# A change to a kernel

A Trainium2 kernel in raw Bass. Each change is traced through the code before it is run; then its result is given, and at the end why.

## The inputs

From the reference program:

~~~python
kernel_name = 'mk_seq_preln_d2_jaxref_r8_7bec94'
~~~

The reference program's inputs, by name, type and shape:

~~~text
L0_attn_hidden_states: float32 [2, 512, 256]
L0_attn_k_cache: float32 [2, 512, 16, 16]
L0_attn_v_cache: float32 [2, 512, 16, 16]
L0_attn_cos: float32 [2, 512, 16]
L0_attn_sin: float32 [2, 512, 16]
L0_attn_Wq: float32 [256, 256]
L0_attn_Wk: float32 [256, 256]
L0_attn_Wv: float32 [256, 256]
L0_attn_Wo: float32 [256, 256]
L0_attn_Wg: float32 [256, 256]
L0_attn_Wb: float32 [256, 16]
L0_attn_conv_wq: float32 [256, 4]
L0_attn_conv_wk: float32 [256, 4]
L0_attn_conv_wv: float32 [256, 4]
L0_attn_norm_w: float32 [16]
L0_ffn_gate_w: float32 [8, 256]
L0_ffn_expert_fc1: float32 [8, 176, 256]
L0_ffn_expert_fc2: float32 [8, 176, 256]
L0_ffn_expert_proj: float32 [8, 256, 176]
L0_ffn_shared_fc1: float32 [704, 256]
L0_ffn_shared_fc2: float32 [704, 256]
L0_ffn_shared_proj: float32 [256, 704]
L0_ffn_shared_gate_w: float32 [1, 256]
L1_attn_Wqkv: float32 [256, 2560]
L1_attn_Wo: float32 [2048, 256]
L1_ffn_gate_w: float32 [16, 256]
L1_ffn_w_gate: float32 [16, 176, 256]
L1_ffn_w_up: float32 [16, 176, 256]
L1_ffn_w_down: float32 [16, 256, 176]
~~~

## The kernel

This version passes the check below. Parts that the changes do not touch are left out, as marked.

~~~python
from contextlib import ExitStack
import numpy as np
import concourse.bass as bass
from concourse import mybir
P = 128
BATCH, SEQ, DIM = 2, 512, 256
TOK = BATCH * SEQ
NT = TOK // P
KD = DIM // P
HALF = TOK // 2
EPS = 1e-5
H0, D0, CONV = 16, 16, 4
CH = 16
NCH = SEQ // CH
HH = P // D0
# ... lines 16 to 41 left out
    def by(self, instruction, k=1):
        self.n += k
        return instruction.then_inc(self.sem, k)
def build(nc, io):
    ctx = ExitStack()
    with ctx:
# ... lines 48 to 51 left out
        bank = [ctx.enter_context(nc.psum_tensor(f"bank{i}", [P, 512], F32)) for i in range(8)]
# ... lines 53 to 55 left out
        ident = sb("ident", [P, P])
# ... lines 57 to 84 left out
        class Norm:
# ... lines 86 to 103 left out
            def act(self, act):
                for half in range(2):
                    tiles = slice(half * 4, half * 4 + 4)
                    act.wait_ge(ln_mv.sem, 4 * half + 4)
                    nc.scalar.activation(std[:, tiles], mv[:, tiles, 1], ACT.Sqrt, bias=eps_ln[:]).then_inc(ln_std, 1)
                for q in range(2 * KD):
                    half, k = q // KD, q % KD
                    act.wait_ge(ln_tp, q + 1)
                    nc.scalar.copy(xnT[:, k, half * HALF:(half + 1) * HALF], bank[q][:]).then_inc(ln_xT, 1)
            def pe(self, pe):
                for q in range(2 * KD):
                    half, k = q // KD, q % KD
                    pe.wait_ge(ln_xn, 4 * (half + 1))
                    for j in range(4):
                        mm = nc.tensor.transpose(bank[q][:, j * P:(j + 1) * P],
                                                 xn[:, half * 4 + j, k * P:(k + 1) * P], ident[:])
                    mm.then_inc(ln_tp, 1)
        norm = Norm()
        rest = make_rest(nc, io, sem, sb, arena, bank, dict(
            x_sb=x_sb, xn=xn, xnT=xnT, ident=ident, causal_t=causal_t, stats=stats, mv=mv, std=std, rstd=rstd,
            eps_ln=eps_ln, warm=warm, rw=rw, tri=tri, w0=w0, s_xres=s_xres, s_const=s_const, n_const=n_const,
            ln_st=ln_st, ln_mv=ln_mv, ln_rs=ln_rs, ln_std=ln_std, ln_xn=ln_xn, ln_tp=ln_tp, ln_xT=ln_xT))
        attn0 = make_attn0(nc, io, sem, sb, arena, bank, rest, dict(
            warm=warm, xnT=xnT, xn=xn, ident=ident, headmask=headmask, w0=w0, wo0=wo0, conv_w=conv_w, norm_w=norm_w,
# ... lines 128 to 131 left out
        def _(sp):
            for j in range(2):
                sp.dma_start(x_sb[:, 2 * j:2 * j + 2, :], io["x"][:, 2 * j:2 * j + 2, :]).then_inc(s_x[j].sem, 16)
            sp.dma_start(ident[:], io["ident"]).then_inc(s_id.sem, 16)
# ... lines 136 to 153 left out
        def _(act):
            act.wait_ge(s_eps, 2)
            nc.scalar.activation(warm[:, 1:2], warm[:, 0:1], ACT.Sqrt)
# ... lines 157 to 170 left out
def make_rest(nc, io, sem, sb, arena, bank, g):
    warm, spare = g["warm"], iter(range(2, 10))
    x_sb, xn, xnT, ident, causal_t, stats, mv, std, rstd, eps_ln, rw, tri, w0 = (
        g[n] for n in ("x_sb", "xn", "xnT", "ident", "causal_t", "stats", "mv", "std", "rstd", "eps_ln", "rw", "tri", "w0"))
# ... lines 175 to 189 left out
    qr, rt, ru, on, oT = (at(16912 + SEQ * i, SEQ) for i in range(5))
# ... lines 191 to 319 left out
    class Rest:
# ... lines 321 to 328 left out
        def ln_std(self, act, e):
            sl = 2 * (e % 4)
            act.wait_ge(ln_mv.sem, NT + 2 * e + 2)
            nc.scalar.activation(std[:, sl:sl + 2], mv[:, sl:sl + 2, 1], ACT.Sqrt, bias=eps_ln[:]).then_inc(ln_std, 1)
# ... lines 333 to 342 left out
        def ln_turn(self, pe, e):
            pe.wait_ge(ln_xn, NT + 2 * e + 2)
            for k in range(KD):
                for i, n in enumerate(LN[e]):
                    mm = nc.tensor.transpose(LN_BANK[e][:, (2 * k + i) * P:(2 * k + i + 1) * P],
                                             xn[:, n, k * P:(k + 1) * P], ident[:])
            mm.then_inc(ln_tp, 1)
        def ln_evac(self, act, e):
# ... lines 351 to 358 left out
            nc.scalar.copy(dst, src).then_inc(ln_xT, 1)
# ... lines 360 to 372 left out
        def route_a(self, dve, r):
# ... lines 374 to 378 left out
            nc.vector.tensor_tensor(c.lg[:], ps, c.sm[:, 0, :].unsqueeze(2).to_broadcast([P, 4, E]),
# ... lines 380 to 388 left out
        def route_b1(self, dve, r):
# ... lines 390 to 394 left out
            step(dve, nc.vector.tensor_tensor(c.ex[:], c.ex[:], c.sm[:, 1, :].unsqueeze(2).to_broadcast([P, 4, E]), ALU.mult))
            p_i = c.ex.unsqueeze(3).to_broadcast([P, 4, E, E])
            p_j = c.ex.unsqueeze(2).to_broadcast([P, 4, E, E])
            step(dve, nc.vector.tensor_tensor(c.gt[:], p_j, p_i, ALU.is_gt))
            step(dve, nc.vector.tensor_tensor(c.eq[:], p_j, p_i, ALU.is_equal))
        def route_b2(self, dve, r):
# ... lines 401 to 403 left out
            step(dve, nc.vector.tensor_tensor(eqf, eqf, tri[s][:].unsqueeze(1).to_broadcast([P, 4, E * E]), ALU.mult))
# ... lines 405 to 420 left out
        def cw_turn(self, pe, r):
            s, _, bk = RT[r]
            pe.wait_ge(s_cw, r - 1)
            for l in range(4):
                mm = nc.tensor.transpose(bk[0:MOE_GATES[s], l * P:(l + 1) * P], scr[r].cw[:, l, :], ident[:])
            mm.then_inc(s_ct, 1)
        def cw_evac(self, act, r):
            s, _, bk = RT[r]
            act.wait_ge(s_ct, r - 1)
            nc.scalar.copy(cwT[0:MOE_GATES[s], r % 2, :], bk[0:MOE_GATES[s], :]).then_inc(s_cwT, 1)
        def places(self, pe, r):
# ... lines 432 to 440 left out
            for l in range(3):
                mm = nc.tensor.matmul(bk[:, o + E * (l + 1):o + 32].rearrange("p (t e) -> p t e", e=E), ones[:],
                                      dp.mk[:, r, l:l + 1, :].to_broadcast([P, 3 - l, E]),
                                      start=False, stop=(r == 0 and l == 2), skip_group_check=True)
            if r == 1:
                mm = nc.tensor.matmul(bk[:, o:o + 32].rearrange("p (t e) -> p t e", e=E), ones[:],
                                      dp.mks[:, 0:1, :].to_broadcast([P, 4, E]), start=False, stop=True, skip_group_check=True)
# ... lines 448 to 451 left out
        def place_read(self, dve, r):
            dve.wait_ge(s_pf, r + 1)
            ps = bank[7][:, 32 * r:32 * r + 32].rearrange("p (t e) -> p t e", e=8)
            nc.vector.tensor_tensor(dp.pos[:, r, :, :], ps, c_base[:].unsqueeze(1).to_broadcast([P, 4, 8]),
# ... lines 456 to 472 left out
        def block_table(self, dve):
            E, step = MOE[0][0], self.step
            bc = lambda a: a.unsqueeze(1).to_broadcast([P, E, E])
            step(dve, nc.vector.tensor_tensor(dp.over, bank[7][:, 64:64 + E].unsqueeze(2).to_broadcast([P, E, E]), bc(c_edge[:]),
# ... lines 477 to 481 left out
            row = c_row[:].unsqueeze(2).to_broadcast([P, NB, E])
            step(dve, nc.vector.tensor_tensor(dp.ge, row, dp.ce.unsqueeze(1).to_broadcast([P, NB, E]), ALU.is_ge))
            step(dve, nc.vector.tensor_reduce(dp.ej, dp.ge, AX.X, ALU.add))
            step(dve, nc.vector.tensor_tensor(dp.ge, dp.ge, dp.nb.unsqueeze(1).to_broadcast([P, NB, E]), ALU.mult))
# ... lines 486 to 491 left out
        def place_back(self, dve):
# ... lines 493 to 496 left out
            step(dve, nc.vector.tensor_tensor(v(dp.gp), v(dp.pos), dp.dl.unsqueeze(1).to_broadcast([P, 8, E]), ALU.add))
# ... lines 498 to 505 left out
        def block_turn(self, pe, j):
# ... lines 507 to 511 left out
            for k in range(KD):
                mm = nc.tensor.transpose(b_x[:, k * P:(k + 1) * P], xg[:, j % 3, k * P:(k + 1) * P], ident[:])
# ... lines 514 to 528 left out
        def block_hidden(self, pe, j):
# ... lines 530 to 534 left out
            for q in range(2):
                mm = nc.tensor.transpose(b_h[0:HB, q * P:(q + 1) * P], bh[:, j % 2, q * HB:(q + 1) * HB], ident[:])
# ... lines 537 to 547 left out
        def block_x(self, act, j):
# ... lines 549 to 551 left out
            nc.scalar.copy(xgT[:, j % 2, :, :], b_x[:, 0:DIM].rearrange("p (k n) -> p k n", k=KD)).then_inc(s_bxe, 1)
# ... lines 553 to 557 left out
        def block_y(self, act, j):
# ... lines 559 to 561 left out
            nc.scalar.copy(yo[:, j % 3, :], b_yb[:, 0:DIM]).then_inc(s_bye, 1)
# ... lines 563 to 609 left out
        def load_cb(self, sp, M):
# ... lines 611 to 614 left out
            for a, b, e in pieces[M]:
                src = cw_dram[2 * s + half, e:e + 1, c0:c0 + n].to_broadcast([b - a, n])
# ... lines 617 to 621 left out
        def sp(self, sp, attn0):
            sp.wait_ge(attn0.s_ft, 8)
# ... lines 624 to 627 left out
            zeros = attn0.zeros.unsqueeze(1).to_broadcast([P, 13, DIM])
# ... lines 629 to 690 left out
        def pool(self, pool):
# ... lines 692 to 717 left out
            for n in range(NH):
                pool.wait_ge(s_ex, n + 1)
                for o, gap in ((0, 512), (P_OFF[3], P)):
                    blocks = pr[:, o:o + 2 * gap].rearrange("p (a n) -> p a n", a=2)[:, :, 0:P]
                    nc.gpsimd.tensor_tensor(blocks, blocks, causal_t[:].unsqueeze(1).to_broadcast([P, 2, P]),
# ... lines 723 to 827 left out
        def turn(self, pe, n):
            for pair in range(2):
                pe.wait_ge(s_on, n * 2 + 1 + pair)
                for t in range(2):
                    o = (pair * 2 + t) * P
                    mm = nc.tensor.transpose(b_o[pair][:, t * P:(t + 1) * P], on[:, o:o + P], ident[:])
# ... lines 834 to 985 left out
        def v_evac(self, act, grp, src):
            act.wait_ge(s_v, grp + 1)
            nc.scalar.copy(v[:, grp, :, 0:DH], src[:].rearrange("p (k d) -> p k d", k=KT)).then_inc(s_ve, 1)
        def act(self, act, attn0):
            attn0.act_std(act, 3)
            self.ln_std(act, 2)
            for M in range(F0B):
                self.silu(act, M)
                if M == 1:
                    attn0.act_turn(act, 3)
                    self.ready(ACT.Sqrt)
# ... lines 997 to 1018 left out
            for M in range(F0B + 1, F0END):
                self.silu(act, M)
                if M == F0END - 4:
                    self.ready(ACT.Sqrt)
                    self.ln_std(act, 4)
                if M == F0END - 3:
                    self.ready(ACT.Sqrt)
# ... lines 1026 to 1091 left out
        def rotate(self, dve, name, src, dst):
# ... lines 1093 to 1095 left out
            nc.vector.tensor_tensor(rt[0:hd, :], src[hd:P, :], sinT[hd:P, :], ALU.mult).then_inc(s_rot, 1)
            nc.vector.tensor_tensor(rt[hd:P, :], src[0:hd, :], sinT[0:hd, :], ALU.mult).then_inc(s_rot, 1)
            nc.vector.tensor_tensor(ru, src[:], cosT, ALU.mult).then_inc(s_rot, 1)
            dve.wait_ge(s_rot, 3 * r + 3)
            nc.vector.tensor_tensor(dst, rt, ru, ALU.add).then_inc(s_qr, 1)
# ... lines 1101 to 1106 left out
        def dve(self, dve, attn0):
# ... lines 1108 to 1168 left out
            for n in range(NH):
# ... lines 1170 to 1186 left out
                for pair in range(2):
# ... lines 1188 to 1191 left out
                    nc.vector.tensor_tensor(on[:, pair * 2 * P:(pair + 1) * 2 * P].rearrange("p (t d) -> p t d", t=2),
                                            o[:, :, 0:DH],
                                            rc[:, 2 * pair:2 * pair + 2].unsqueeze(2).to_broadcast([P, 2, DH]),
# ... lines 1195 to 1248 left out
def make_attn0(nc, io, sem, sb, arena, bank, rest, g):
    xnT, xn, ident, headmask, w0, wo0, conv_w, norm_w = (
        g[n] for n in ("xnT", "xn", "ident", "headmask", "w0", "wo0", "conv_w", "norm_w"))
# ... lines 1252 to 1256 left out
    rt = at(0, 4096).rearrange("p (n h x) -> p n h x", n=NT, h=H0)
# ... lines 1258 to 1261 left out
    XO = 10240 + 2 * XYW
    comp = at(XO, 4096).rearrange("p (y j u) -> p y j u", y=2, j=CH)
    kc = at(XO + 4096, 2048).rearrange("p (a t) -> p a t", a=KD)
    vc = at(XO + 6144, 2048).rearrange("p (a t) -> p a t", a=KD)
    ftc = at(XO + 4096, 4096).rearrange("p (u y r) -> p u y r", u=P, y=2)
# ... lines 1267 to 1272 left out
    aul = at(XO + 14372, 2048).rearrange("p (j c i) -> p j c i", j=CH, c=8)
    pul = at(XO + 8192, 2048).rearrange("p (j c i) -> p j c i", j=CH, c=8)
    ful = [at(XO + 14372 + 2048 * (1 + y), 2048).rearrange("p (r c j) -> p r c j", r=CH, c=8) for y in range(2)]
# ... lines 1276 to 1283 left out
    hdiag = sb("hdiag", [P, 4, D0])
# ... lines 1285 to 1288 left out
    beta = sb("beta", [P, P])
    kn = sb("kn", [P, P])
    rkn = w0f[:, 1280:1408]
    warm = g["warm"]
    wn = sb("wn", [P, P])
    wz = sb("wz", [P, P])
# ... lines 1295 to 1302 left out
    hmc = lambda h: headmask[:, h * D0:h * D0 + 1]
    hm8 = headmask[:].rearrange("p (h x) -> p h x", x=D0)[:, :, 0]
# ... lines 1305 to 1311 left out
    s_siv = sem("a0_siv")
# ... lines 1313 to 1318 left out
    s_w = sem("a0_w")
    s_wt = sem("a0_wt")
    s_wul = sem("a0_wul")
    s_srk = sem("a0_srk")
# ... lines 1323 to 1328 left out
    s_ua = sem("a0_ua")
    s_uz = sem("a0_uz")
    s_el = sem("a0_el")
    s_qz = sem("a0_qz")
    s_qx = sem("a0_qx")
    s_kt = sem("a0_kt")
    s_rk = sem("a0_rk")
    s_vt = sem("a0_vt")
    s_rv = sem("a0_rv")
    s_kqm = sem("a0_kqm")
    s_kqe = sem("a0_kqe")
    s_g = sem("a0_g")
    s_ge = sem("a0_ge")
    s_ft = sem("a0_ft")
    s_fta = sem("a0_fta")
    s_sda = sem("a0_sda")
    s_sdd = sem("a0_sdd")
    s_sdp = sem("a0_sdp")
    s_xy = sem("a0_xy")
    s_xya = sem("a0_xya")
    s_xyd = sem("a0_xyd")
    s_sz = sem("a0_sz")
    s_seed = sem("a0_seed")
    s_sh = [sem(f"a0_sh{h}") for h in range(2)]
    s_uo = [sem(f"a0_uo{h}") for h in range(2)]
    s_uba = [sem(f"a0_uba{h}") for h in range(2)]
    s_ubd = [sem(f"a0_ubd{h}") for h in range(2)]
    s_su = [sem(f"a0_su{h}") for h in range(2)]
    s_oe = [sem(f"a0_oe{h}") for h in range(2)]
    s_fsq = sem("a0_fsq")
    s_fss = sem("a0_fss")
    s_fsd = sem("a0_fsd")
    s_fri = sem("a0_fri")
    s_fy = sem("a0_fy")
    s_ftt = sem("a0_ftt")
    s_fte = sem("a0_fte")
    s_fo = sem("a0_fo")
    s_one = sem("a0_one")
# ... lines 1367 to 1373 stand in the diff
    b_ft = (bank[4], bank[5], bank[7])
    early = bank[0:4]
    def fi_of(i):
        t, b, hh = i // 4, i // 2 % 2, i % 2
        return t, b, hh
    def xy_bank(i):
        return b_xy if i >= 4 else early[i]
    def xy_at(c, q):
        u, v, e = c // 4 % 2, c // 2 % 2, c % 2
        o = c // 8 % 2 * XYW + v * 2112 + u * 1056 + e * 512 + q * P
        return xyf[:, o:o + P]
    def place_c(c):
        return c // 2 % 2 * 4 + c // 4 * 2 + c % 2
    def xy_to(i, y, v):
        t, b, hh = fi_of(i)
        o = t % 2 * XYW + v * 2112 + 2 * hh * P + b * 64 + 32 * (y ^ v)
        return bass.AP(xyf.tensor, xyf.offset + o, [list(xyf.ap[0]), [P, 2], [528, 4], [1, CH]])
    def xy_x(i):
        t, b, hh = fi_of(i)
        o = t % 2 * XYW + 2 * hh * P + b * 64
        return bass.AP(xyf.tensor, xyf.offset + o, [list(xyf.ap[0]), [P, 2], [2112 + 32, 2], [528, 4], [1, CH]])
    def xy_from(i, y):
        return xy_bank(i)[:].rearrange("p (q y v c i) -> p q y v c i", q=2, y=2, v=2, c=4)[:, :, y, :, :, :]
    el_t, el_z, el_n = {}, {}, 0
    for m in range(CH + 2):
        el_n += (m < CH - 1) + (1 <= m - 2)
        if m < CH - 1:
            el_n += 1
            el_t[m] = el_n
        if 1 <= m - 2:
            el_n += 1
            el_z[m - 2] = el_n
    class Attn0:
        def __init__(self):
            self.s_ft, self.s_xy, self.s_xyd, self.s_sh, self.s_oe = s_ft, s_xy, s_xyd, s_sh, s_oe
            self.s_sz, self.zeros = s_sz, place[:].rearrange("p h x -> p (h x)")
        def sp(self, sp):
            sp.wait_ge(s_qz, 1)
            sp.wait_ge(s_siq, KD)
            for q in range(4):
                for j in range(4):
                    o = q % 2 * 64 + j * D0
                    sp.dma_start(qx[32 * j:32 * j + D0, q, :], qc[o:o + D0, q // 2, :]).then_inc(s_qx, 16)
        def pe(self, pe):
# ... lines 1418 to 1434 left out
            def betas():
                for n in range(NT):
                    for k in range(KD):
                        mm = nc.tensor.matmul(bank[0][:, n * H0:(n + 1) * H0], xnT[:, k, n * P:(n + 1) * P],
                                              w0[:, B_, k, ::D0], start=(k == 0), stop=(k == KD - 1),
                                              skip_group_check=True)
                mm.then_inc(s_b, 1)
            def sums(src, ready, dst, done):
                for a in range(KD):
                    pe.wait_ge(ready, a + 1)
                    for n in range(NT):
                        mm = nc.tensor.matmul(dst[:, n * H0 + a * 8:n * H0 + a * 8 + 8], src[:, a, n * P:(n + 1) * P],
# ... lines 1447 to 1458 left out
                        pe.wait_ge(s_pe, 12)
                    for y, src in enumerate((kc, qc)):
                        for r in range(4):
                            o = b * SEQ + t * P + (r if y == 0 else r % 2 * 2 + r // 2) * 32
                            mm = nc.tensor.matmul(bank[4 + gi % 4][r * 32:(r + 1) * 32, y * 256:(y + 1) * 256],
                                                  src[:, a, o:o + 32],
                                                  kbd[e % 3][:, b, 2 * r:2 * r + 2, :, :].rearrange("p c h j -> p (c h j)"),
                                                  start=True, stop=True, skip_group_check=True)
                    mm.then_inc(s_gr, 1)
            def turn_k(i):
                for j in range(4):
                    m = 4 * i + j
                    n, a = m // 2, m % 2
                    mm = nc.tensor.transpose(bank[1 + i % 2][:, j * P:(j + 1) * P], kc[:, a, n * P:(n + 1) * P], ident[:])
                mm.then_inc(s_kt, 1)
            grams(0, 0)
            grams(0, 1)
            betas()
            sums(sq[0], s_sqk, bank[3], s_ssk)
            grams(0, 2)
            grams(0, 3)
            pe.wait_ge(s_bs, 1)
            for i in range(4):
                grams(1, i)
                if i >= 2:
                    pe.wait_ge(s_rk, i - 1)
                turn_k(i)
            pe.wait_ge(s_w, 5)
            nc.tensor.transpose(bank[3][:, 0:P], wn[:], ident[:]).then_inc(s_wt, 1)
            for i in range(8):
                y, j0 = i // 4, 4 * (i % 4)
                if i == 0:
                    pe.wait_ge(s_cmp, 16)
                if i == 4:
                    pe.wait_ge(s_ua, 1)
                if i > 4:
                    pe.wait_ge(s_ua, i - 3)
# ... lines 1496 to 1501 stand in the diff
                    pe.wait_ge(s_uz, 3)
                if u == 1:
                    pe.wait_ge(s_uz, 4)
                if u >= 2:
                    pe.wait_ge(s_kqe, u - 1)
                for a in range(KD):
                    for b in range(BATCH):
                        o = b * SEQ + u * 64
                        mm = nc.tensor.matmul(bank[6 + u % 2][b * 64:(b + 1) * 64, a * 256:(a + 1) * 256],
                                              kc[:, a, o:o + 64], place[:].rearrange("p h x -> p (h x)"),
                                              start=True, stop=True, skip_group_check=True)
# ... lines 1513 to 1527 stand in the diff
                for j in range(2):
                    n = 2 * i + j
                    for k in range(KD):
                        mm = nc.tensor.matmul(bank[4 + i % 2][:, j * DIM:(j + 1) * DIM], xnT[:, k, n * P:(n + 1) * P],
                                              w0[:, G_, k, :], start=(k == 0), stop=(k == KD - 1), skip_group_check=True)
                mm.then_inc(s_g, 1)
            for i in range(8):
                y, r0 = i % 2, i // 2 * 4
                if i == 0:
                    pe.wait_ge(s_ge, 4)
                pe.wait_ge(s_el, el_z[r0 + 3] if y else el_t[r0 + 2])
                if i >= 3:
                    pe.wait_ge(s_fta, i - 2)
                for r in range(4):
                    mm = nc.tensor.transpose(b_ft[i % 3][:, r * P:(r + 1) * P],
                                             ful[y][:, r0 + r, :, :].rearrange("p c j -> p (c j)"), ident[:])
                mm.then_inc(s_ft, 1)
            def units(i):
                t, b, hh = fi_of(i)
                n = b * 4 + t
                if i == 0:
# ... lines 1549 to 1555 stand in the diff
                pe.wait_ge(s_sdd, i + 1)
                pe.wait_ge(s_sdp, i + 1)
                for hq in range(2):
                    for h in range(4):
                        mm = nc.tensor.matmul(xy_bank(i)[h * 32:(h + 1) * 32, hq * 256:(hq + 1) * 256],
                                              rt[:, n, hh * 8 + hq * 4 + h, :],
                                              ftbd[i % 3][:, hq * 4 + h, :, :, :].rearrange("p y c r -> p (y c r)"),
                                              start=True, stop=True, skip_group_check=True)
                mm.then_inc(s_xy, 1)
            for i in range(4):
                units(i)
            pe.wait_ge(s_seed, 1)
            for h in range(2):
                nc.tensor.matmul(sacc[h][:, 0:256], ident[:], seed, start=True, stop=False, skip_group_check=True)
            for c in range(NCH):
                t, c8, par, u, s = c // 8, c % 8, c % 2, c // 4, c // 2 % 2
                if c8 == 0:
                    pe.wait_ge(s_xya, 4 * t + 4)
                    pe.wait_ge(s_xyd, 4 * t + 4)
                for h in range(2):
                    pe.wait_ge(s_sh[h], c + 1)
                    if par == 0 and c >= 4:
                        pe.wait_ge(s_oe[h], c // 2 - 1)
                    for j in range(2):
                        hq = 2 * h + j
                        mm = nc.tensor.matmul(uo[h][s][:, j * P:(j + 1) * P],
                                              xy_at(c, hq), sh[:, hq, :],
                                              start=(par == 0 and j == 0), stop=(par == 1), skip_group_check=True)
                    mm.then_inc(s_uo[h], 1)
                if par == 0 and c < 24:
                    units(4 + c // 2)
                if t and c8 == 4:
                    self.fin_turn(pe, t - 1)
                if t and c8 == 5:
                    self.fin_out(pe, t - 1)
                if c in (18, 26):
                    pe.wait_ge(s_xres.sem, t - 1)
                    rest.ln_turn(pe, t - 2)
# ... lines 1594 to 1606 left out
        def fin_turn(self, pe, t):
# ... lines 1608 to 1611 left out
            for j in range(4):
                mm = nc.tensor.transpose(b_fin[:, j * P:(j + 1) * P], fsq[:, j * P:(j + 1) * P], ident[:])
# ... lines 1614 to 1622 left out
        def act(self, act):
            act.wait_ge(s_pz, 3)
            def pads(t):
                for b in range(BATCH):
                    for a in range(KD):
                        q = t * 4 + b * 2 + a
                        act.wait_ge(s_pp, q + 1)
                        nc.scalar.copy(pad[t][:, a, b, CONV - 1:PADW], bank[4 + q % 4][:]).then_inc(s_pe, 1)
# ... lines 1631 to 1640 left out
            def cme(gi):
# ... lines 1642 to 1644 left out
                act.wait_ge(s_w, 1)
# ... lines 1646 to 1655 left out
                        qc[:, a, :].rearrange("p (n v u x) -> p n v u x", n=NT, v=2, u=2)[:, :, :, u, :],
                        qpre[:, a, :].rearrange("p (n u v x) -> p n v u x", n=NT, v=2, u=2)[:, :, :, u, :],
                        ACT.Silu)
                ins.then_inc(s_siq, 1)
            def silu_v(a):
                act.wait_ge(s_cvv, 4 * (a + 1))
                nc.scalar.activation(vc[:, a, :], vc[:, a, :], ACT.Silu).then_inc(s_siv, 1)
            pads(0)
            nc.scalar.activation(warm[:, 1:2], warm[:, 0:1], ACT.Silu)
            pads(1)
            silu_k(0)
            silu_k(1)
            act.wait_ge(s_sik, 1)
            kb(0)
            silu_q(0)
            pads(2)
            kb(1)
            silu_q(1)
            act.wait_ge(s_sik, 2)
            for a in range(KD):
                nc.scalar.activation(sq[0][:, a, :], kc[:, a, :], ACT.Square).then_inc(s_sqk, 1)
            kb(2)
            for e in range(8):
                cme(2 * e)
                cme(2 * e + 1)
                if e + 3 < 8:
                    kb(e + 3)
                if e == 1:
                    act.wait_ge(s_siq, 2)
                    for a in range(KD):
                        for u in range(2):
                            ins = nc.scalar.activation(
                                sq[1][:, a, :].rearrange("p (n u v x) -> p n u v x", n=NT, v=2, u=2)[:, :, u, :, :],
                                qc[:, a, :].rearrange("p (n v u x) -> p n v u x", n=NT, v=2, u=2)[:, :, :, u, :],
                                ACT.Square)
                        ins.then_inc(s_sqq, 1)
                if e == 2:
                    act.wait_ge(s_b, 1)
# ... lines 1694 to 1699 stand in the diff
                    act.wait_ge(s_pz, 6)
                for jj in range(4):
                    j = 4 * i + jj
# ... lines 1703 to 1736 stand in the diff
            def xye(i):
                act.wait_ge(s_xy, i + 1)
                if i == 0:
                    act.wait_ge(s_sz, 1)
                if i >= 8:
                    act.wait_ge(s_uo[0], 8 * (i // 4 - 1))
                    act.wait_ge(s_uo[1], 8 * (i // 4 - 1))
                nc.scalar.copy(xy_x(i), xy_from(i, 0)).then_inc(s_xya, 1)
            for i in range(4):
                spread(i)
            for i in range(4):
                xye(i)
            spread(4)
            act.wait_ge(s_one, 1)
            for c in range(NCH):
                t, c8, par, u, s = c // 8, c % 8, c % 2, c // 4, c // 2 % 2
                if c < NCH - 1:
                    for h in range(2):
                        act.wait_ge(s_uo[h], c + 1)
                        if c == 0:
                            act.wait_ge(s_sz, 2)
                        if c >= 1:
                            act.wait_ge(s_su[h], c)
                        rows = slice(s * 32, s * 32 + 32)
                        src = uo[h][s][rows, 0:256].rearrange("p (j b n) -> p j b n", j=2, b=2)[:, :, 0, :]
                        dst = ub[s][rows, 2 * h:2 * h + 2, 0:64]
                        if par:
                            ins = nc.scalar.activation(dst, src, ACT.Copy, scale=evod[rows, 1:2])
                        else:
                            ins = nc.scalar.copy(dst, src)
                        ins.then_inc(s_uba[h], 1)
                if c == NCH - 1:
                    rest.exps(act, 0)
                if par:
                    for h in range(2):
                        act.wait_ge(s_uo[h], c + 1)
                        if c8 == 1 and t >= 2:
                            act.wait_ge(s_fy, 2 * (t - 2) + 1)
                        for b in range(BATCH):
                            o = b * 64 + (1 - s) * 32
                            pr = c8 // 2
                            ins = nc.scalar.copy(
# ... lines 1779 to 1795 left out
        def act_std(self, act, t):
            act.wait_ge(s_fss, 2 * t + 2)
            nc.scalar.activation(fst[1], fst[0], ACT.Sqrt).then_inc(s_fsd, 1)
        def act_turn(self, act, t):
            act.wait_ge(s_ftt, t + 1)
            nc.scalar.copy(fyt, b_fin[:]).then_inc(s_fte, 1)
        def pool(self, pool):
            for t in range(3):
                pool.memset(pad[t][:, :, :, 0:CONV - 1], 0.0).then_inc(s_pz, 1)
            pool.memset(xyf, 0.0).then_inc(s_sz, 1)
            pool.memset(place[:], 0.0).then_inc(s_pz, 1)
            pool.wait_ge(s_pz, 4)
            pool.wait_ge(s_cst.sem, g["n_cst"])
            pool.wait_ge(g["s_id"].sem, 16)
            nc.gpsimd.tensor_copy(place[:, :, 0:D0], ident[:].rearrange("p (h d) -> p h d", d=D0)).then_inc(s_one, 1)
            for e in range(8):
                a, t = e // 4, e % 4
                pool.wait_ge(s_sik, a + 1)
                if e >= 3:
                    pool.wait_ge(s_gr, 2 * (e - 3) + 2)
                for h in KBP:
                    ins = nc.gpsimd.tensor_scalar(
                        kbd[e % 3][:, :, :, h, :],
                        kc[:, a, :].rearrange("p (b t c j) -> p b t c j", b=BATCH, t=4, c=8)[:, :, t, :, :],
                        hmc(h), 1.0, ALU.mult, ALU.mult)
                ins.then_inc(s_kbp, 1)
            pool.wait_ge(s_gr, 16)
            pool.memset(ful[0], 0.0).then_inc(s_pz, 1)
            pool.memset(ful[1], 0.0).then_inc(s_pz, 1)
            pool.wait_ge(s_pz, 6)
            for r in range(CH):
                ins = pool.memset(ful[0][:, r, :, r:r + 1], 1.0)
            ins.then_inc(s_pz, 1)
            pool.wait_ge(s_const.sem, n_const)
            for k in range(KD):
                nc.gpsimd.tensor_scalar(wo0[:, k, :], wo0[:, k, :], norm_w[:, 0:1], 1.0, ALU.mult, ALU.mult).then_inc(s_one, 1)
            pool.wait_ge(s_ut, 8)
            pool.memset(at(XO, 4096), 0.0).then_inc(s_qz, 1)
            nc.gpsimd.memset(hdiag[:], 0.0).then_inc(s_pz, 1)
            nc.gpsimd.memset(seed, 0.0).then_inc(s_pz, 1)
            pool.wait_ge(s_pz, 9)
            for h in range(4):
                rows = slice(32 * h, 32 * h + 32)
                nc.gpsimd.memset(hdiag[rows, h, :], 1.0)
                for x in range(4):
                    ins = nc.gpsimd.tensor_copy(seed[rows, x * 64 + h * D0:x * 64 + (h + 1) * D0],
# ... lines 1842 to 1847 stand in the diff
            pool.memset(place[:], 0.0).then_inc(s_sz, 1)
            def spread(i):
                t, b, hh = fi_of(i)
# ... lines 1851 to 1862 stand in the diff
            def finish_sq(t):
                o = fin[t % 2]
                pool.wait_ge(s_oe[0], 4 * t + 4)
                pool.wait_ge(s_oe[1], 4 * t + 4)
                if t:
                    pool.wait_ge(s_ftt, t)
                nc.gpsimd.tensor_tensor(fsq, o, o, ALU.mult).then_inc(s_fsq, 1)
            def finish_y(t):
                o = fin[t % 2]
                pool.wait_ge(s_fri, t + 1)
                ov = o.rearrange("p (n d) -> p n d", d=D0)
                nc.gpsimd.tensor_tensor(fsq.rearrange("p (n d) -> p n d", d=D0), ov,
                                        fst[2].unsqueeze(2).to_broadcast([P, 32, D0]), ALU.mult).then_inc(s_fy, 1)
                pool.wait_ge(s_fy, 2 * t + 1)
                v = fsq.rearrange("p (b c) -> p b c", b=2)
                nc.gpsimd.tensor_tensor(v, v, gate[:].rearrange("p (b t) c -> p b t c", b=2)[:, :, t, :],
                                        ALU.mult).then_inc(s_fy, 1)
            for i in range(NFI):
                spread(i)
                if i >= 8 and i % 4 == 0:
                    finish_sq(i // 4 - 2)
                if i >= 8 and i % 4 == 1:
                    finish_y(i // 4 - 2)
            for t in range(2, 4):
                finish_sq(t)
                finish_y(t)
        def dve(self, dve):
            def tap_op(t, a, tap, xc, sig, base, bs=slice(0, BATCH)):
                src = pad[t][:, a, bs, tap:tap + SEQ]
                dst = xc[:, a, :].rearrange("p (b t) -> p b t", b=BATCH)[:, bs, :]
                w = conv_w[:, t, a, tap:tap + 1]
                if tap == 0:
                    ins = nc.vector.tensor_scalar(dst, src, w, None, ALU.mult)
                else:
                    dve.wait_ge(sig, base + tap)
                    ins = nc.vector.scalar_tensor_tensor(out=dst, in0=src, scalar=w, in1=dst, op0=ALU.mult, op1=ALU.add)
                ins.then_inc(sig, 1)
            dve.wait_ge(s_pz, 3)
            dve.wait_ge(s_cst.sem, g["n_cst"])
            par = headmask[:].rearrange("p (q s x) -> p s q x", s=2, x=D0)[:, :, :, 0]
# ... lines 1903 to 1911 left out
            nc.vector.tensor_reduce(evod[:], par, AX.X, ALU.add).then_inc(s_w, 1)
            def cmp_(gi):
# ... lines 1914 to 1917 left out
                if gi == 0:
                    dve.wait_ge(s_w, 1)
# ... lines 1920 to 1926 left out
            def rke(i):
                dve.wait_ge(s_kt, i + 1)
                n0 = 2 * i
                nc.vector.tensor_tensor(rt[:, n0:n0 + 2, :, 0:D0].rearrange("p n h d -> p (n h) d"),
                                        bank[1 + i % 2][:].rearrange("p (m d) -> p m d", d=D0),
                                        wz[:, n0 * H0:(n0 + 2) * H0].unsqueeze(2).to_broadcast([P, 32, D0]),
                                        ALU.mult).then_inc(s_rk, 1)
            for e in range(8):
# ... lines 1935 to 1938 left out
                tap_op(2, e // 4, e % 4, vc, s_cvv, e // 4 * 4)
                if e == 3:
                    dve.wait_ge(s_ssk, 1)
                    nc.vector.tensor_scalar(qn[:], bank[3][:, 0:P], eps_l2c, None, ALU.add).then_inc(s_w, 1)
                    dve.wait_ge(s_w, 2)
                    nc.vector.reciprocal(rkn[:], qn[:]).then_inc(s_w, 1)
                    dve.wait_ge(s_w, 3)
                    dve.wait_ge(s_bs, 1)
                    nc.vector.tensor_tensor(wn[:], rkn[:], beta[:], ALU.mult).then_inc(s_w, 1)
                    dve.wait_ge(s_w, 4)
                    nc.vector.tensor_scalar(wz[:], wn[:], -1.0, None, ALU.mult).then_inc(s_w, 1)
                    dve.wait_ge(s_w, 5)
                    dve.wait_ge(s_siq, 2)
                if e >= 4:
                    rke(e - 4)
            for i in range(4):
                dve.wait_ge(s_ut, i + 1)
                if i == 0:
                    dve.wait_ge(s_wul, 1)
                nc.vector.tensor_tensor(aul[:, 4 * i:4 * i + 4].rearrange("p j c i -> p j (c i)"),
                                        bank[4 + i][:].rearrange("p (j n) -> p j n", j=4),
                                        wul[:].unsqueeze(1).to_broadcast([P, 4, P]), ALU.mult).then_inc(s_ua, 1)
            dve.wait_ge(s_ua, 4)
            dve.wait_ge(s_pz, 7)
            for m in range(CH + 2):
                i, z = m, m - 2
                if i < CH - 1:
                    n, w = CH - 1 - i, i + 1
                    tt = tmp[0][:, 0:n * 8 * w].rearrange("p (r c j) -> p r c j", r=n, c=8)
                    if m:
                        dve.wait_ge(s_el, el_t[m - 1])
                    nc.vector.tensor_tensor(tt, aul[:, i, :, i + 1:CH].rearrange("p c r -> p r c").unsqueeze(3).to_broadcast([P, n, 8, w]),
                                            ful[0][:, i, :, 0:w].unsqueeze(1).to_broadcast([P, n, 8, w]),
                                            ALU.mult).then_inc(s_el, 1)
                if z >= 1:
                    nz = CH - z
                    tz = tmp[1][:, 0:nz * 8 * z].rearrange("p (r c j) -> p r c j", r=nz, c=8)
                    dve.wait_ge(s_el, el_z[z - 1] if z > 1 else el_t[z - 1])
                    dve.wait_ge(s_uz, z // 4 + 1)
                    nc.vector.tensor_tensor(tz, pul[:, z, :, z:CH].rearrange("p c r -> p r c").unsqueeze(3).to_broadcast([P, nz, 8, z]),
                                            ful[0][:, z, :, 0:z].unsqueeze(1).to_broadcast([P, nz, 8, z]),
                                            ALU.mult).then_inc(s_el, 1)
                if i < CH - 1:
                    dve.wait_ge(s_el, el_t[m] - (1 if z >= 1 else 0) - 0 - (0 if z >= 1 else 1))
                    dst = ful[0][:, i + 1:CH, :, 0:w]
                    nc.vector.tensor_tensor(dst, dst, tt, ALU.subtract).then_inc(s_el, 1)
                if z >= 1:
# ... lines 1986 to 2013 stand in the diff
            def xye(i):
                t, b, hh = fi_of(i)
                n = b * 4 + t
                dve.wait_ge(s_xya, i + 1)
                if i == 0:
                    dve.wait_ge(s_qx, 16 * 16)
                for v in range(2):
                    o = n * P + v * 64
                    ins = nc.vector.tensor_tensor(xy_to(i, 1, v), xy_from(i, 1)[:, :, v, :, :],
                                                  qx[:, 2 * hh:2 * hh + 2, o:o + 64].rearrange("p q (c i) -> p q c i", c=4),
                                                  ALU.add)
                ins.then_inc(s_xyd, 1)
            for i in range(4):
                spread(i)
            dve.wait_ge(s_ssq, 1)
            nc.vector.tensor_scalar(qn[:], bank[6][:, 0:P], eps_l2c, 16e-5, ALU.add, ALU.mult).then_inc(s_w, 1)
            for i in range(4):
                xye(i)
            dve.wait_ge(s_seed, 1)
            for h in range(2):
                nc.vector.tensor_copy(sh[:, 2 * h:2 * h + 2, :].rearrange("p q n -> p (q n)"), seed).then_inc(s_sh[h], 1)
            spread(4)
            for c in range(NCH):
                t, c8, par, u, s = c // 8, c % 8, c % 2, c // 4, c // 2 % 2
                if c < NCH - 1:
                    for h in range(2):
                        dve.wait_ge(s_uo[h], c + 1)
                        if c == 0:
                            dve.wait_ge(s_sz, 2)
                        if c >= 1:
                            dve.wait_ge(s_su[h], c)
                        rows = slice(64 + s * 32, 64 + s * 32 + 32)
                        src = uo[h][s][rows, 0:256].rearrange("p (j b n) -> p j b n", j=2, b=2)[:, :, 1, :]
                        dst = ub[s][rows, 2 * h:2 * h + 2, 64:P]
                        if par:
                            ins = nc.vector.tensor_scalar(dst, src, evod[rows, 1:2], None, ALU.mult)
                        else:
                            ins = nc.vector.tensor_copy(dst, src)
                        ins.then_inc(s_ubd[h], 1)
                    for h in range(2):
                        dve.wait_ge(s_su[h], c + 1)
                        dst = sh[:, 2 * h:2 * h + 2, :].rearrange("p q (b n) -> p (q b) n", b=2)
                        nc.vector.tensor_tensor(dst, sacc[h][:, 0:256].rearrange("p (x n) -> p x n", x=4),
                                                hdiag[:].rearrange("p h d -> p (h d)").unsqueeze(1).to_broadcast([P, 4, 64]),
# ... lines 2058 to 2074 left out
        def fin_ss(self, dve, t):
            dve.wait_ge(s_fsq, t + 1)
            nc.vector.tensor_reduce(fst[2], fsq.rearrange("p (n d) -> p n d", d=D0), AX.X, ALU.add).then_inc(s_fss, 1)
            dve.wait_ge(s_fss, 2 * t + 1)
            nc.vector.scalar_tensor_tensor(out=fst[0].rearrange("p (b h) -> p b h", b=2),
                                           in0=fst[2].rearrange("p (b h) -> p b h", b=2), scalar=1.0 / D0,
# ... lines 2081 to 2090 left out
def layouts(inp):
# ... lines 2092 to 2109 left out
        E, K, F, S = MOE[s]
# ... lines 2111 to 2121 left out
    out["ident"] = np.eye(P, dtype=np.float32)
    out["identb"] = np.eye(P).astype(mybir.dt.np(BF16))
    same = p[:, None] // D0 == p[None, :] // D0
# ... lines 2125 to 2139 left out
    if "attn0" in STAGES:
        ws = [f("L0_attn_Wk"), f("L0_attn_Wq"), f("L0_attn_Wv"), np.repeat(f("L0_attn_Wb"), D0, axis=1),
# ... lines 2142 to 2160 left out
~~~

## The check

Each version is built for the chip and then run in the instruction-level simulator with its race detector on. The run must end, and the outputs must be finite and agree with the reference within bounds. A version can fail by a data race, a semaphore race, a deadlock, NaN or inf, wrong values, a read of memory that it has not written, or a refusal by the build. The simulator fills memory that was never written with NaN and refuses most reads of bytes that still belong to an earlier tile. The race detector takes semaphore waits and drains, with what follows from them, as order. Queue order serves between TensorE's matmuls and transposes, except in the row-tile case below; on another engine it does not order a compute instruction's write after an earlier compute instruction's read, whatever the distance. It also counts as data races, when nothing orders them, two engines on one PSUM bank and 32-partition quadrant, reads included; two matmuls from different row tiles of one tiling mode into one bank and quadrant; and two Pool instructions in which different Q7 cores both read or both write the same 16 partitions, the cores being counted from each operand's start partition. A wait on an engine's compute instruction covers its earlier compute instructions. Most reads of SBUF or PSUM bytes last written under another tensor's name are refused, padding included.

## Change 1, to the kernel above

~~~diff
--- before.py
+++ after.py
@@ -1367,7 +1367,9 @@
     K_, Q_, V_, B_, G_ = range(5)
     NFI = 16
     KBP, KBA = range(0, 4), range(4, 8)
-    SDD, SDA, SDP = range(0, 3), range(3, 5), range(5, 8)
+    def spread_of(i):
+        a, b = (3, 6) if i < 4 else (3, 5)
+        return range(0, a), range(a, b), range(b, 8)
     uo = [[bank[0], bank[1]], [bank[2], bank[3]]]
     sacc = [bank[4], bank[5]]
     b_xy, b_fin = bank[6], bank[7]
@@ -1496,6 +1498,15 @@
                 for j in range(4):
                     mm = nc.tensor.transpose(bank[4 + i % 4][:, j * P:(j + 1) * P], comp[:, y, j0 + j, :], ident[:])
                 mm.then_inc(s_ut, 1)
+            pe.wait_ge(s_rk, 4)
+            pe.wait_ge(s_siv, 2)
+            pe.wait_ge(s_wul, 1)
+            for i in range(4):
+                for j in range(4):
+                    m = 4 * i + j
+                    n, a = m // 2, m % 2
+                    mm = nc.tensor.transpose(bank[i][:, j * P:(j + 1) * P], vc[:, a, n * P:(n + 1) * P], ident[:])
+                mm.then_inc(s_vt, 1)
             pe.wait_ge(s_one, 1)
             for u in range(8):
                 if u == 0:
@@ -1513,15 +1524,6 @@
                 mm.then_inc(s_kqm, 1)
             pe.wait_ge(s_kqe, 8)
             sums(sq[1], s_sqq, bank[6], s_ssq)
-            pe.wait_ge(s_rk, 4)
-            pe.wait_ge(s_siv, 2)
-            pe.wait_ge(s_wul, 1)
-            for i in range(4):
-                for j in range(4):
-                    m = 4 * i + j
-                    n, a = m // 2, m % 2
-                    mm = nc.tensor.transpose(bank[i][:, j * P:(j + 1) * P], vc[:, a, n * P:(n + 1) * P], ident[:])
-                mm.then_inc(s_vt, 1)
             for i in range(4):
                 if i >= 2:
                     pe.wait_ge(s_ge, i - 1)
@@ -1549,7 +1551,7 @@
                     pe.wait_ge(s_rv, 4)
                     pe.wait_ge(s_fta, 8)
                 if i == 4:
-                    pe.wait_ge(s_w, 7)
+                    pe.wait_ge(s_w, 6)
                 if i >= 5:
                     pe.wait_ge(s_xyd, i)
                 pe.wait_ge(s_sda, i + 1)
@@ -1694,6 +1696,10 @@
                     nc.scalar.activation(beta[:], bank[0][:, 0:P], ACT.Sigmoid).then_inc(s_bs, 1)
             act.wait_ge(s_wt, 1)
             nc.scalar.copy(wul[:], bank[3][:, 0:P]).then_inc(s_wul, 1)
+            act.wait_ge(s_w, 3)
+            nc.scalar.activation(kn[:], rkn[:], ACT.Sqrt).then_inc(s_srk, 1)
+            silu_v(0)
+            silu_v(1)
             for i in range(4):
                 act.wait_ge(s_ut, 5 + i)
                 if i == 0:
@@ -1703,34 +1709,34 @@
                     nc.scalar.copy(ful[1][:, j:CH, :, j].rearrange("p r c -> p c r"),
                                          bank[4 + i][:, jj * P:(jj + 1) * P].rearrange("p (c r) -> p c r", c=8)[:, :, j:CH])
                 nc.scalar.copy(pul[:, 4 * i:4 * i + 4].rearrange("p j c i -> p (j c i)"), bank[4 + i][:]).then_inc(s_uz, 1)
+            for i in range(4):
+                act.wait_ge(s_vt, i + 1)
+                nc.scalar.copy(rt[:, 2 * i:2 * i + 2, :, D0:32].rearrange("p n h d -> p (n h) d"),
+                               bank[i][:].rearrange("p (m d) -> p m d", d=D0)).then_inc(s_siv, 1)
             for u in range(8):
                 act.wait_ge(s_kqm, u + 1)
                 nc.scalar.copy(kq[:, u, :], bank[6 + u % 2][:]).then_inc(s_kqe, 1)
-                if u == 0:
-                    silu_v(0)
-                    silu_v(1)
             for i in range(4):
                 act.wait_ge(s_g, i + 1)
                 nc.scalar.activation(gate[:, 2 * i:2 * i + 2, :].rearrange("p n c -> p (n c)"), bank[4 + i % 2][:],
                                      ACT.Sigmoid).then_inc(s_ge, 1)
-            act.wait_ge(s_w, 3)
-            nc.scalar.activation(kn[:], rkn[:], ACT.Sqrt).then_inc(s_srk, 1)
             for i in range(8):
-                y, r0 = i % 2, i // 2 * 4
+                y, r0, n = i % 2, i // 2 * 4, 2 if i == 7 else 4
                 act.wait_ge(s_ft, i + 1)
-                nc.scalar.copy(ftc[:, :, y, r0:r0 + 4].rearrange("p u r -> p r u"),
-                               b_ft[i % 3][:].rearrange("p (r u) -> p r u", r=4)).then_inc(s_fta, 1)
+                nc.scalar.copy(ftc[:, :, y, r0:r0 + n].rearrange("p u r -> p r u"),
+                               b_ft[i % 3][:, 0:n * P].rearrange("p (r u) -> p r u", r=n)).then_inc(s_fta, 1)
             def spread(i):
                 t, b, hh = fi_of(i)
                 u0 = (b * 4 + t) * 16 + hh * 8
                 if i == 0:
                     act.wait_ge(s_fta, 8)
+                    act.wait_ge(s_el, el_n + 1)
                     act.wait_ge(s_cvv, 8)
                     act.wait_ge(s_ssq, 1)
                 if i >= 3:
                     act.wait_ge(s_xy, i - 2)
                 src = ftc[:, u0:u0 + 8, :, :].rearrange("p u y r -> p (u y) r")
-                for c in SDA:
+                for c in spread_of(i)[1]:
                     ins = nc.scalar.activation(ftbd[i % 3].rearrange("p h y c r -> p (h y) c r")[:, :, place_c(c), :], src,
                                                ACT.Copy, scale=hmc(c))
                 ins.then_inc(s_sda, 1)
@@ -1842,6 +1848,15 @@
                                                 ident[rows, 32 * h + D0:32 * h + 32])
             ins.then_inc(s_seed, 1)
             pool.wait_ge(s_seed, 1)
+            pool.wait_ge(s_rk, 4)
+            pool.wait_ge(s_srk, 1)
+            nc.gpsimd.tensor_tensor(wz[:], kn[:], beta[:], ALU.mult).then_inc(s_srk, 1)
+            pool.wait_ge(s_srk, 2)
+            for i in range(4):
+                pool.wait_ge(s_siv, KD + i + 1)
+                v = rt[:, 2 * i:2 * i + 2, :, D0:32].rearrange("p n h d -> p (n h) d")
+                nc.gpsimd.tensor_tensor(v, v, wz[:, 2 * i * H0:(2 * i + 2) * H0].unsqueeze(2).to_broadcast([P, 32, D0]),
+                                        ALU.mult).then_inc(s_rv, 1)
             pool.wait_ge(s_b, 1)
             pool.wait_ge(s_g, 4)
             pool.memset(ubf, 0.0).then_inc(s_sz, 1)
@@ -1851,12 +1866,13 @@
                 u0 = (b * 4 + t) * 16 + hh * 8
                 if i == 0:
                     pool.wait_ge(s_fta, 8)
+                    pool.wait_ge(s_el, el_n + 1)
                     pool.wait_ge(s_cvv, 8)
                     pool.wait_ge(s_ssq, 1)
                 if i >= 3:
                     pool.wait_ge(s_xy, i - 2)
                 src = ftc[:, u0:u0 + 8, :, :].rearrange("p u y r -> p (u y) r")
-                for c in SDP:
+                for c in spread_of(i)[2]:
                     ins = nc.gpsimd.tensor_scalar(ftbd[i % 3].rearrange("p h y c r -> p (h y) c r")[:, :, place_c(c), :], src,
                                                   hmc(c), 1.0, ALU.mult, ALU.mult)
                 ins.then_inc(s_sdp, 1)
@@ -1986,28 +2002,21 @@
                     dve.wait_ge(s_el, el_z[z] - 1 - (1 if i < CH - 1 else 0))
                     dst = ful[1][:, z:CH, :, 0:z]
                     nc.vector.tensor_tensor(dst, dst, tz, ALU.add).then_inc(s_el, 1)
-            dve.wait_ge(s_rk, 4)
-            dve.wait_ge(s_srk, 1)
-            nc.vector.tensor_tensor(wz[:], kn[:], beta[:], ALU.mult).then_inc(s_w, 1)
-            dve.wait_ge(s_w, 6)
-            for i in range(4):
-                dve.wait_ge(s_vt, i + 1)
-                n0 = 2 * i
-                nc.vector.tensor_tensor(rt[:, n0:n0 + 2, :, D0:32].rearrange("p n h d -> p (n h) d"),
-                                        bank[i][:].rearrange("p (m d) -> p m d", d=D0),
-                                        wz[:, n0 * H0:(n0 + 2) * H0].unsqueeze(2).to_broadcast([P, 32, D0]),
-                                        ALU.mult).then_inc(s_rv, 1)
+            dve.wait_ge(s_ft, 8)
+            nc.vector.tensor_copy(ftc[:, :, 1, CH - 2:CH].rearrange("p u r -> p r u"),
+                                  b_ft[7 % 3][:, 2 * P:].rearrange("p (r u) -> p r u", r=2)).then_inc(s_el, 1)
             def spread(i):
                 t, b, hh = fi_of(i)
                 u0 = (b * 4 + t) * 16 + hh * 8
                 if i == 0:
                     dve.wait_ge(s_fta, 8)
+                    dve.wait_ge(s_el, el_n + 1)
                     dve.wait_ge(s_ssq, 1)
                     dve.wait_ge(s_cvv, 8)
                 if i >= 3:
                     dve.wait_ge(s_xy, i - 2)
                 src = ftc[:, u0:u0 + 8, :, :].rearrange("p u y r -> p (u y) r")
-                for c in SDD:
+                for c in spread_of(i)[0]:
                     ins = nc.vector.tensor_scalar(ftbd[i % 3].rearrange("p h y c r -> p (h y) c r")[:, :, place_c(c), :], src,
                                                   hmc(c), None, ALU.mult)
                 ins.then_inc(s_sdd, 1)
~~~

### Trace

1. The hunks in order.
- a. `SDD, SDA, SDP` become `spread_of(i)`, the split of the eight `ftbd` columns over DVE, ACT and Pool.
- b, c. PE: the `vc` transposes into `bank[0..3]` (`s_vt`) move ahead of the `kq` matmuls, with their waits on `s_rk`, `s_siv`, `s_wul`.
- d. PE `units(4)`: `s_w` 7 becomes 6.
- e. ACT: the Sqrt into `kn` (`s_srk`) and `silu_v(0)`, `silu_v(1)` move to just after the `wul` copy.
- f. ACT: new copies `bank[i]` to `rt[..., D0:32]`, incrementing `s_siv`. The `ftc` copy for i = 7 shrinks to n = 2. `spread(0)` waits on `s_el >= el_n + 1`.
- g, h. Pool: writes `wz`, scales `rt[..., D0:32]` in place (`s_rv`), takes the same `s_el` wait.
- i. DVE: the `wz` and `s_rv` block goes. A new `tensor_copy` reads `b_ft[7 % 3][:, 2 * P:]` into `ftc[:, :, 1, 14:16]` and increments `s_el`.

2. `spread_of`. For i = 0..3 the ranges are 0-2, 3-5, 6-7; for i = 4..15 they are 0-2, 3-4, 5-7. Each c in 0..7 has one writer and no range is empty, so `ins` is always bound. PE waits on `s_sda`, `s_sdd`, `s_sdp` at i + 1 before reading `ftbd[i % 3]`.

3. `s_w` count. Printed increments on DVE: `evod` 1, `qn` 2, `rkn` 3, `wn` 4, `wz` 5. The old `wz` write made 6 and the later `qn` from `bank[6]` made 7. With the old write gone, that `qn` read makes 6. `units(4)` writes `b_xy` = `bank[6]` after `pe.wait_ge(s_w, 6)`, which still names the same read. ACT's `act.wait_ge(s_w, 3)` covers `rkn`. Lines 2058 to 2074 are left out and any use of `s_w` there cannot be traced.

4. Can the moved transposes overwrite a bank still being read? `bank[0]` was last read by ACT's Sigmoid into `beta`; PE passed `pe.wait_ge(s_bs, 1)`. `bank[1]` and `bank[2]` were read by `rke(0..3)`, closed by `pe.wait_ge(s_rk, 4)`. `bank[3]` was read by the `wul` copy, closed by `pe.wait_ge(s_wul, 1)`. The source `vc` is ready at `s_siv >= 2`. Increments 3 to 6 each follow `act.wait_ge(s_vt, i + 1)`, hence follow PE's wait, so only the two `silu_v` can meet 2.

5. Does the new order form a cycle? ACT runs `wul`, Sqrt, `silu_v` (needs `s_cvv` 4 and 8 from the DVE tap loop), then waits on `s_ut` 5..8. PE's `s_ut` loop needs `s_cmp` 16 and `s_ua`; DVE's `s_ua` needs `s_ut` and `s_wul`. None of these needs `s_vt`. PE then transposes `vc`, and its `kq` matmuls need `s_uz` 3 and 4, which ACT gives before its new copies. `s_kqe` follows the copies, which need only `s_vt`, already issued. Pool waits on `s_siv` 3..6 after `s_seed`; `s_qz` and `s_pz` 7 were given earlier. The chain has no loop in the printed lines.

6. Pool's new work. All operands are in SBUF. `wz` was read by `rke`, and `pool.wait_ge(s_rk, 4)` orders the overwrite. `s_srk` goes 1 (ACT), then 2 (Pool, after waiting for 1), and `pool.wait_ge(s_srk, 2)` orders the read of `wz`. `beta` is ordered through ACT's Sqrt, which follows the Sigmoid on ACT and is covered by the same wait. Trip i = 0 waits `s_siv` 3 for `rt[:, 0:2]`, trip 3 waits 6 for `rt[:, 6:8]`. Shapes are [128, 32, 16] against 512 PSUM columns. All operands start at partition 0 with 128 partitions. `pe.wait_ge(s_rv, 4)` in `units(0)` follows `s_siv` 6, so it orders both the `rt` read and the rewrite of `bank[0..3]` after ACT's reads. Whether `rt = at(0, 4096)` shares arena bytes with something live at this earlier time is set in lines left out.

7. `s_el` count. Per m the loop adds 2 for m < 15 and 2 for m >= 3 up to 17, so `el_n` = 30 + 30 = 60. The new copy makes 61, the value the three `spread(0)` wait for. PE's last wait is `el_z[15]` = 60 at i = 7 (y = 1, r0 = 12). The copy follows `dve.wait_ge(s_ft, 8)`, which PE gives after that wait, so 61 cannot arrive before it.

8. Coverage of `ftc`. For i = 7, ACT writes r = 12, 13 from columns 0:256; DVE writes r = 14, 15 from columns 256:512. Together they fill `ftc[:, :, 1, 12:16]`. The values would be right.

9. Are the two reads of step 8 kept apart? `b_ft = (bank[4], bank[5], bank[7])` and 7 % 3 = 1, so both read `bank[5]`. PE's trip i = 7 writes four transposes there and increments `s_ft` to 8. ACT: `act.wait_ge(s_ft, i + 1)` with i = 7 waits for 8, then `nc.scalar.copy` reads `bank[5][:, 0:256]` on partitions 0 to 127. DVE: `dve.wait_ge(s_ft, 8)`, then `nc.vector.tensor_copy` reads `bank[5][:, 256:512]` on partitions 0 to 127. The bank is [128, 512] fp32, one 2 KiB bank, and all four quadrants are shared.

10. Is there an indirect order? ACT's copy signals `s_fta` = 8. DVE's only wait on that value is `dve.wait_ge(s_fta, 8)` inside `spread(0)`, after the copy. Before the copy DVE has waited on `s_uz` up to 4, given by ACT long before its `ftc` loop, and on `s_ft` 8, which carries PE's `pe.wait_ge(s_fta, i - 2)` = 5 only. In the other direction, ACT's wait on `s_el` 61 stands in `spread(0)`, after its copy. Neither read is ordered before the other. The Trainium skill, page "PSUM — Partial Sum Buffer", states that a ScalarE read and a VectorE read on one bank and quadrant collide even at disjoint columns, and the check counts reads by two engines on one bank and quadrant as a race. This is a data race on `bank[5]`.

11. Waits lost with the DVE block: `s_rk` 4, `s_srk` 1, `s_w` 6, `s_vt` 1..4. DVE no longer touches `bank[0..3]` until `xye(i)`, behind `s_xya`. Its write to `ftc`, which overlays `kc` and `vc`, follows `s_ft` 8; PE increments that after its last matmul and transpose reads of both, and a wait on an engine's compute instruction covers its earlier compute instructions.

12. Weighing. Steps 2 to 8 and 11 close on printed waits, with no deadlock, count error or wrong value found. The pair of reads in steps 9 and 10 is released by the same `s_ft` = 8 and is unordered on every schedule. Nothing earlier in the printed lines fails. The version is expected to fail on a PSUM bank conflict between ACT and DVE on `bank[5]`.

Verdict before the run: it fails with a data race (chance of passing: 4 in 100).

### Result

The version failed with a data race.

~~~text
PsumBankConflict: PSUM bank conflict (core 0): Activation READ(bank5) and the earlier DVE READ(bank5) both use PSUM bank 5, partitions 0-31, and nothing orders them: the earlier instruction is DVE instruction #164 and engine Activation is only synchronized with DVE instructions through #163.
Prior Instruction I-7547 : DVE TensorCopy wait:S[a0_ft]>=8 out=[dt.float32@arena_set+22814:[[39300, 128], [1, 2], [32, 128]]] in=[dt.float32@bank5_set+256:[[512, 128], [1, 256]]]  update:S[a0_el]++1
Current Instruction I-1608 : ACT TensorCopy wait:S[a0_ft]>=8 out=[dt.float32@arena_set+22812:[[39300, 128], [1, 2], [32, 128]]] in=[dt.float32@bank5_set:[[512, 128], [1, 256]]]  update:S[a0_fta]++1
~~~

## Trying a fix

Steps 9 and 10 found this fault. The message's Activation copy I-1608 and DVE copy I-7547 both wait on `a0_ft` >= 8 and read `bank5`, at offsets 0 and 256. The repair can order them or separate their banks; separate banks keep the split concurrent.

~~~diff
--- before.py
+++ after.py
@@ -1540,7 +1540,7 @@
                 pe.wait_ge(s_el, el_z[r0 + 3] if y else el_t[r0 + 2])
                 if i >= 3:
-                    pe.wait_ge(s_fta, i - 2)
+                    pe.wait_ge(s_fta, 6 if i == 7 else i - 2)
                 for r in range(4):
-                    mm = nc.tensor.transpose(b_ft[i % 3][:, r * P:(r + 1) * P],
+                    mm = nc.tensor.transpose(b_ft[2 if i == 7 and r >= 2 else i % 3][:, r * P:(r + 1) * P],
                                              ful[y][:, r0 + r, :, :].rearrange("p c j -> p (c j)"), ident[:])
                 mm.then_inc(s_ft, 1)
@@ -2005,5 +2005,5 @@
             dve.wait_ge(s_ft, 8)
             nc.vector.tensor_copy(ftc[:, :, 1, CH - 2:CH].rearrange("p u r -> p r u"),
-                                  b_ft[7 % 3][:, 2 * P:].rearrange("p (r u) -> p r u", r=2)).then_inc(s_el, 1)
+                                  b_ft[2][:, 2 * P:].rearrange("p (r u) -> p r u", r=2)).then_inc(s_el, 1)
             def spread(i):
                 t, b, hh = fi_of(i)
~~~

The last two transposes go to `bank[7]`, which DVE reads while ACT reads `bank[4]` or `bank[5]`. ACT's previous read of `bank[7]`, trip 5, is closed by `s_fta` 6, which needs only `s_ft` 6, so no cycle arises. PE's `s_sdd` wait precedes its later use of `bank[7]`. The remaining risk is a hidden fault in left-out lines, such as an `s_w` count or arena overlap; it is modest. Chance of passing: 87 in 100.

The patched version passed the check.

The run confirms that splitting trip 7 over `bank[5]` and `bank[7]` removes the reported conflict, and that no hidden fault followed; the patched version was not run on a chip. It cures the fault and keeps the split between ACT and DVE. It gives up some overlap: PE's trip 7 waits for `s_fta` 6 instead of 5, before its first two transposes too. Making DVE's copy wait for `s_fta` 8 would also mend it, one copy after the other. No run tested a hunk alone.

## Why change 1 failed

The deciding rule comes from the check, and the Trainium skill, page "PSUM — Partial Sum Buffer", agrees: two engines on one bank and quadrant collide, read against read and disjoint columns included. Before the change ACT alone read the transposes in `b_ft`.

A chip could be harmed: by that page, reads that overlap in time raise `PSUM_COLLISION` (status 1004) and mostly return wrong data (not run).

The trace in hindsight. Steps 9 and 10 decided it, and they hold. The count of step 7 holds too: `el_n` = 30 + 30 = 60. Steps 3 and 6 left doubts on left-out lines (other uses of `s_w`, arena sharing of `rt`), and steps 4, 5 and 11 rested on printed lines only. The patched version leaves those lines as the change made them and passes, which settles those doubts for the simulator, not for the chip. The trace named no second fault, and the run showed none.

To carry over. When the evacuation of one PSUM bank is split between ScalarE and VectorE, check bank and quadrant rather than columns: if nothing orders one read before the other, directly or through other waits, the check counts a race and the reads can collide on a chip, unless the halves sit in different banks or quadrants.
